# Rescheduling of the token-preparation transposes, group-norm statistics and weight splits around the last band-conv step and the first expert's hidden layer, with part of the hidden split moved from VectorE to ScalarE

A Trainium2 kernel in raw Bass, reviewed for correctness before it was run.

## The reference

~~~python
import numpy as np
import jax
import jax.numpy as jnp
def _softmax(x, axis=-1):
    return jax.nn.softmax(x, axis=axis)
def _gelu(x):
    return jax.nn.gelu(x, approximate=True)
def _silu(x):
    return jax.nn.silu(x)
def _sigmoid(x):
    return jax.nn.sigmoid(x)
def _layernorm(x, axis=-1, eps=1e-05):
    m = jnp.mean(x, axis=axis, keepdims=True)
    v = jnp.var(x, axis=axis, keepdims=True)
    return (x - m) / jnp.sqrt(v + eps)
def _scatter_add(tgt, idx, src, axis=0):
    return tgt.at[idx].add(src)
def _segment_sum(src, seg, n):
    return jax.ops.segment_sum(src, seg, n)
kernel_name = 'mk_conv_preact_d4_conv_nchw8_r4_8d78a8'
def setup_inputs(seed: int=0):
    np.random.seed(seed)
    _w = jnp.asarray
    def _rec_inputs():
        import jax
        import jax.numpy as jnp
        _gk = jax.random.key(seed)
        x = -0.0001546 + 1 * jax.random.normal(jax.random.fold_in(_gk, 1), (4, 8, 256, 256), jnp.float32)
        return x
    x = _rec_inputs()
    def _L0_conv_setup():
        import jax, jax.numpy as jnp
        import numpy as np
        key = jax.random.key(seed)
        k1, k2, k3 = jax.random.split(key, 3)
        x = jax.random.normal(k1, (16, 8, 256, 256), dtype=jnp.float32)
        weight = jax.random.normal(k2, (8, 8, 3, 3), dtype=jnp.float32) * 0.1
        bias = jax.random.normal(k3, (8,), dtype=jnp.float32) * 0.1
        return {'x': x, 'weight': weight, 'bias': bias}
    _L0_conv_all = _L0_conv_setup()
    _L0_conv_in = {k: v for k, v in _L0_conv_all.items() if k in ('weight', 'bias')}
    del _L0_conv_all
    def _L1_conv_setup():
        import jax, jax.numpy as jnp
        import numpy as np
        key = jax.random.key(seed)
        k1, k2, k3 = jax.random.split(key, 3)
        x = jax.random.normal(k1, (16, 8, 256, 256), dtype=jnp.float32)
        weight = jax.random.normal(k2, (8, 8, 3, 3), dtype=jnp.float32) * 0.1
        bias = jax.random.normal(k3, (8,), dtype=jnp.float32) * 0.1
        return {'x': x, 'weight': weight, 'bias': bias}
    _L1_conv_all = _L1_conv_setup()
    _L1_conv_in = {k: v for k, v in _L1_conv_all.items() if k in ('weight', 'bias')}
    del _L1_conv_all
    def _L2_conv_setup():
        import jax, jax.numpy as jnp
        import numpy as np
        B, E, N, D, F = (2, 8, 256, 256, 1024)
        key = jax.random.key(seed)
        k_x, k_w1, k_w2 = jax.random.split(key, 3)
        x = jax.random.normal(k_x, (B, E, N, D), dtype=jnp.float32)
        w1 = jax.random.normal(k_w1, (E, D, F), dtype=jnp.float32) * (1.0 / np.sqrt(D))
        b1 = jnp.zeros((E, F), dtype=jnp.float32)
        w2 = jax.random.normal(k_w2, (E, F, D), dtype=jnp.float32) * (1.0 / np.sqrt(F))
        b2 = jnp.zeros((E, D), dtype=jnp.float32)
        return {'x': x, 'w1': w1, 'b1': b1, 'w2': w2, 'b2': b2}
    _L2_conv_all = _L2_conv_setup()
    _L2_conv_in = {k: v for k, v in _L2_conv_all.items() if k in ('w1', 'b1', 'w2', 'b2')}
    del _L2_conv_all
    def _L3_conv_setup():
        import jax, jax.numpy as jnp
        import numpy as np
        key = jax.random.key(seed)
        k1, k2, k3 = jax.random.split(key, 3)
        x = jax.random.normal(k1, (16, 8, 256, 256), dtype=jnp.float32)
        weight = jax.random.normal(k2, (8, 8, 3, 3), dtype=jnp.float32) * 0.1
        bias = jax.random.normal(k3, (8,), dtype=jnp.float32) * 0.1
        return {'x': x, 'weight': weight, 'bias': bias}
    _L3_conv_all = _L3_conv_setup()
    _L3_conv_in = {k: v for k, v in _L3_conv_all.items() if k in ('weight', 'bias')}
    del _L3_conv_all
    return {'x': x, 'L0_conv_weight': _L0_conv_in['weight'], 'L0_conv_bias': _L0_conv_in['bias'], 'L1_conv_weight': _L1_conv_in['weight'], 'L1_conv_bias': _L1_conv_in['bias'], 'L2_conv_w1': _L2_conv_in['w1'], 'L2_conv_b1': _L2_conv_in['b1'], 'L2_conv_w2': _L2_conv_in['w2'], 'L2_conv_b2': _L2_conv_in['b2'], 'L3_conv_weight': _L3_conv_in['weight'], 'L3_conv_bias': _L3_conv_in['bias']}
def reference(x, L0_conv_weight, L0_conv_bias, L1_conv_weight, L1_conv_bias, L2_conv_w1, L2_conv_b1, L2_conv_w2, L2_conv_b2, L3_conv_weight, L3_conv_bias):
    import jax
    import jax.numpy as jnp
    def _L0_conv_ref(x, weight, bias):
        import jax, jax.numpy as jnp
        import numpy as np
        out = jax.lax.conv_general_dilated(x, weight, window_strides=(1, 1), padding=((1, 1), (1, 1)), dimension_numbers=('NCHW', 'OIHW', 'NCHW'))
        return out + bias[None, :, None, None]
    def _L1_conv_ref(x, weight, bias):
        import jax, jax.numpy as jnp
        import numpy as np
        out = jax.lax.conv_general_dilated(x, weight, window_strides=(1, 1), padding=((1, 1), (1, 1)), dimension_numbers=('NCHW', 'OIHW', 'NCHW'))
        return out + bias[None, :, None, None]
    def _L2_conv_ref(x, w1, b1, w2, b2):
        import jax, jax.numpy as jnp
        import numpy as np
        B, E, N, D, F = (2, 8, 256, 256, 1024)
        h = jnp.einsum('bend,edf->benf', x, w1) + b1[None, :, None, :]
        h = jax.nn.gelu(h, approximate=False)
        out = jnp.einsum('benf,efd->bend', h, w2) + b2[None, :, None, :]
        return out
    def _L3_conv_ref(x, weight, bias):
        import jax, jax.numpy as jnp
        import numpy as np
        out = jax.lax.conv_general_dilated(x, weight, window_strides=(1, 1), padding=((1, 1), (1, 1)), dimension_numbers=('NCHW', 'OIHW', 'NCHW'))
        return out + bias[None, :, None, None]
    def _gn(v, G=4, eps=1e-05):
        B_, C_, H_, W_ = v.shape
        g = v.reshape(B_, G, C_ // G, H_, W_)
        m = jnp.mean(g, axis=(2, 3, 4), keepdims=True)
        s = jnp.var(g, axis=(2, 3, 4), keepdims=True)
        return ((g - m) / jnp.sqrt(s + eps)).reshape(v.shape)
    def _ln_c(v, eps=1e-06):
        m = jnp.mean(v, axis=1, keepdims=True)
        s = jnp.var(v, axis=1, keepdims=True)
        return (v - m) / jnp.sqrt(s + eps)
    def _ln_t(v, eps=1e-05):
        m = jnp.mean(v, axis=-1, keepdims=True)
        s = jnp.var(v, axis=-1, keepdims=True)
        return (v - m) / jnp.sqrt(s + eps)
    def _to_tokens(v):
        B_, C_, H_, W_ = v.shape
        return v.reshape(B_, C_, H_ * W_).transpose(0, 2, 1)
    def _from_tokens(t, like):
        B_, C_, H_, W_ = like.shape
        return t.transpose(0, 2, 1).reshape(B_, C_, H_, W_)
    x = x + _L0_conv_ref(_gn(x), L0_conv_weight, L0_conv_bias)
    x = x + _L1_conv_ref(_gn(x), L1_conv_weight, L1_conv_bias)
    x = x + _L2_conv_ref(_gn(x), L2_conv_w1, L2_conv_b1, L2_conv_w2, L2_conv_b2)
    x = x + _L3_conv_ref(_gn(x), L3_conv_weight, L3_conv_bias)
    return x
_drawn_inputs = setup_inputs
def setup_inputs(seed=0):
    import zlib
    import numpy as np
    out = dict(_drawn_inputs(seed))
    spreads = {'L2_conv_b1': (0.0, 0.284), 'L2_conv_b2': (0.0, 0.1)}
    factors = {}
    for name, (base, spread) in spreads.items():
        noise = np.random.default_rng([zlib.crc32(name.encode()), seed]).standard_normal(out[name].shape)
        drawn = base * np.exp(spread * noise) if base else spread * noise
        out[name] = jnp.asarray(drawn.astype(out[name].dtype))
    for name, factor in factors.items():
        out[name] = (out[name] * factor).astype(out[name].dtype)
    return out
~~~

## The kernel before

This version passed the check below.

Parts that the change does not touch are left out, as marked.

~~~python
from contextlib import ExitStack
import concourse.bass as bass
from concourse import mybir
ALU = mybir.AluOpType
ACT = mybir.ActivationFunctionType
F32 = mybir.dt.float32
F16 = mybir.dt.float16
U32 = mybir.dt.uint32
ds = bass.ds
P = 128
NB, NC, NH, NW = 4, 8, 256, 256
R = 8
W2 = 2
HALF_P = NC * R
NT = NH // R
NJ = NW // W2
IMG = NT * NJ
CH = 512
NCH = IMG // CH
TC = CH // NJ
NPR = NCH // 2
QUAD = 4
NQ = NCH // QUAD
PITCH = NJ + 2
GROUP = 2 * R * W2
EPS = 1e-5
NE, NF = 8, 1024
LAST = NE - 2
ENDING = ((LAST, 0, LAST), (LAST + 1, 0, LAST + 1), (LAST, 1, LAST + 2), (LAST + 1, 1, LAST + 3))
FT = NF // P
DH = W2
NPAIR = NB // 2
NBLK = 2
TOK = NBLK * P
BLOCKS = 2 * NBLK
XS, WS, HS = 64.0, 256.0, 16.0
HK = 48
KH = HK + 1
ABOVE, BELOW, THIRD, DEAL = 0, 1, 2, 3
SIDE, EDGE, CWN = P, P + HALF_P, P + 2 * HALF_P
RING = 5
G_RING = 4
G2_BANK, TR_BANK, STAT_BANK, LAST_STAT_BANK = 4, 6, 5, 6
L3_BANKS = (1, 2, 3, 0, 7, 4, 5)
WARM_UP = 8
WARM_TILES = 14
THIRDS_BY_ACT = ((0, 0), (8, 0), (9, 0), (10, 0), (11, 0))
RSTD_STEPS = 3
HALO_HALF = 128
X0_CUTS = (0, 3, 5, 7, 8)
PRODUCTS = ((0, 0), (1, 0), (0, 1))
def pieces(g):
    if g == 0:
        return [(0, 1), (1, 1), (2, 2), (4, 1), (5, 1), (6, 2)]
    return [(0, 2), (2, 2), (4, 1), (5, 1), (6, 2)]
PIECES = [(g, i, n) for g in range(12) for i, n in pieces(g)]
PIECE_OF = {(g, i + k): m for m, (g, i, n) in enumerate(PIECES) for k in range(n)}
FIRST_PIECE = {g: PIECE_OF[g, 0] for g in range(12)}
ORDER = [("c", g, i) for g in range(8) for i in range(NCH)]
ORDER += [("y", b, i) for b in range(3) for i in range(NCH)]
ORDER += [("c", 8, i) for i in range(QUAD)] + [("y", 3, i) for i in range(QUAD)]
ORDER += [("c", 8, i) for i in range(QUAD, NCH)] + [("y", 3, i) for i in range(QUAD, NCH)]
ORDER += [("c", 9, i) for i in range(NCH)]
ORDER += [("c", g, i) for g in range(10, 12) for i in range(NCH)]
X_NEW_AT = {k: n + 1 for n, k in enumerate(ORDER)}
PREPARED = {(6, 0, 1): (0, 1), (6, QUAD, 0): (2, 3), (6, QUAD, 1): (4, 5),
            (7, 0, 0): (6, 7), (7, 0, 1): (8, 9), (7, QUAD, 0): (10, 11),
            (7, QUAD, 1): (12, 13, 14, 15)}
def stat_of_step(g):
    return g if g < 8 else g + 4
def image_of_step(g):
    return g % 4
SLOTS = 3
SLOT = [g % SLOTS for g in range(8)] + [g % SLOTS for g in range(4)]
HAD = [max((f for f in range(g) if SLOT[f] == SLOT[g]), default=None) for g in range(12)]
USES = [SLOT[:g].count(SLOT[g]) for g in range(12)]
def bass_program(nc, x, consts, ones, cw, w1, w2, yd, out):
    ctx = ExitStack()
    def at(name, offset, shape, dt):
        return nc.alloc_sbuf_tensor_at(name, shape, dt, offset=offset)
    def sem(name):
        return nc.alloc_semaphore(name)
    base = (nc.sbuf_base + 31) // 32 * 32
    X_OFF = base
    XY_OFF = X_OFF + NB * IMG * 4
    XN_OFF = XY_OFF + NB * IMG * 4
    XN_SLOT = 2 * NT * PITCH * 2
    HALO_OFF = XN_OFF + 2 * XN_SLOT
    CW_OFF = HALO_OFF + 2 * XN_SLOT
    SCR_OFF = CW_OFF + 3 * 2 * CWN * 2
    C_OFF = SCR_OFF + 2 * 2 * CH * 4
    X = at("X", X_OFF, [P, NB * IMG], F32)
    XT = at("XT", XY_OFF, [P, NB, DH, NE, 2, TOK], F16)
    YT = at("YT", XY_OFF, [P, NB, NBLK, NE, NW], F32)
    YX = at("YX", XY_OFF, [P, NB * IMG], F32)
    XN = [at(f"XN{s}", XN_OFF + s * XN_SLOT, [P, 2, NT, PITCH], F16) for s in range(2)]
    HALO = [at(f"HALO{s}", HALO_OFF + s * XN_SLOT, [P, 2, NT, PITCH], F16) for s in range(2)]
    THIRD_OFF = XY_OFF + 3 * IMG * 4 - 2 * XN_SLOT
    XN.append(at("XN2", THIRD_OFF, [P, 2, NT, PITCH], F16))
    HALO.append(at("HALO2", THIRD_OFF + XN_SLOT, [P, 2, NT, PITCH], F16))
    HID = [at(f"HID{p}", XN_OFF + p * XN_SLOT, [P, 2, FT, CH], F16) for p in range(NPAIR)]
    W1F = at("W1F", HALO_OFF, [P, DH * NF], F32)
    W1S = at("W1S", HALO_OFF + DH * NF * 4, [P, 2, DH * NF], F16)
    W2F = at("W2F", HALO_OFF + XN_SLOT, [P, FT * NW], F32)
    W2S = at("W2S", HALO_OFF + XN_SLOT + FT * NW * 4, [P, 2, FT * NW], F16)
    YL = at("YL", XY_OFF + 2 * IMG * 4, [P, BLOCKS, NW], F32)
    PRE = at("PRE", XY_OFF + 3 * IMG * 4, [P, NCH, CH], F32)
    PRE3 = at("PRE3", XN_OFF + XN_SLOT, [P, NCH, CH], F32)
    CWF = at("CWF", XY_OFF, [P, 3, CWN], F32)
    CWT = at("CWT", CW_OFF, [P, 2, 3, CWN], F16)
    SCR = at("SCR", SCR_OFF, [P, 2, 2 * CH], F32)
    o = C_OFF
    CONST = at("CONST", o, [P, 2 * P + FT * NE + NJ], F32); o += (2 * P + FT * NE + NJ) * 4
    ST = at("ST", o, [P, 4, NCH, 6], F32); o += 4 * NCH * 6 * 4
    MV = at("MV", o, [P, 16, 2], F32); o += 16 * 2 * 4
    SM = at("SM", o, [P, 16, 5], F32); o += 16 * 5 * 4
    SC = at("SC", o, [P, 16, 2], F32); o += 16 * 2 * 4
    RS = at("RS", o, [P, 8], F32); o += 32
    assert o <= nc.sbuf_usable_end, (o, nc.sbuf_usable_end)
    IDF, GRP, BT = CONST[:, 0:P], CONST[:, P:2 * P], CONST[:, 2 * P:2 * P + FT * NE]
    B2 = CONST[:, 2 * P + FT * NE:]
    HALF = RS[:, 2:3]
    PS = nc.alloc_psum_tensor("PS", [P, 8 * CH], F32)
    def bank(k, p0=0, p1=P):
        if isinstance(k, int):
            return PS[p0:p1, k * CH:(k + 1) * CH]
        return PS[p0:p1, ds(k * CH, CH)]
    def conv_bank(q):
        return q % RING if q < 8 * NCH else L3_BANKS[(q - 8 * NCH) % len(L3_BANKS)]
    def stat_psum(n, col):
        k = STAT_BANK if n < 12 else LAST_STAT_BANK
        return PS[:, k * CH + col:k * CH + col + 1]
    def pre(m):
        return PRE[:, m % NCH] if m < 3 * NCH else PRE3[:, m % NCH]
# ... lines 135 to 143 left out
    def y_last(p, k):
        if p == 0:
            return SCR[:, k // 2, CH + k % 2 * NW:CH + (k % 2 + 1) * NW]
        return YL[:, k]
    def y_image(b):
        return YX[:, (0, 1, 0, 3)[b] * IMG:((0, 1, 0, 3)[b] + 1) * IMG]
    def y_chunk(b, i):
        return y_image(b)[:, i * CH:(i + 1) * CH]
    def load_outputs(queue, b, rows):
        queue.dma_start(y_image(b)[rows], yd[b][rows]).then_inc(y_in[b], 16)
# ... lines 154 to 159 left out
    def x_chunk(b, i, n=1):
        return X[:, b * IMG + i * CH:b * IMG + (i + n) * CH]
    x0_in = [sem(f"x0_in{k}") for k in range(4)]
    x1_in = [sem(f"x1_in{k}") for k in range(2)]
# ... lines 164 to 195 left out
    g1_mm = sem("g1_mm")
    gelu_ok = sem("gelu_ok")
    hid_hi, hid_ok = sem("hid_hi"), sem("hid_ok")
    g2_mm = sem("g2_mm")
    yt_ok = sem("yt_ok")
# ... lines 201 to 228 left out
    def _(sp):
# ... lines 230 to 238 left out
        def halo_half(g, half):
# ... lines 240 to 242 left out
            if half == 0:
                if HAD[g] is not None:
                    sp.wait_ge(conv_mm, 2 * NCH * (HAD[g] + 1))
                sp.wait_ge(pads_ok[s], 1 if g < 8 else 2)
# ... lines 247 to 262 left out
        def store(b, first):
            for i in range(first, first + QUAD, 2):
                sp.wait_ge(x_new, X_NEW_AT["c", 8 + b, i + 1])
                sp.dma_start(out[b][:, i * CH:(i + 2) * CH], x_chunk(b, i, 2)
                             ).then_inc(out_done, 16)
        def store_last(n, k):
# ... lines 269 to 330 left out
        for i in range(NCH):
            sp.wait_ge(x_new, X_NEW_AT["c", 11, i])
            sp.dma_start(out[NB - 1][:, i * CH:(i + 1) * CH], x_chunk(NB - 1, i)
                         ).then_inc(out_done, 16)
        sp.wait_ge(out_done, 16 * (NPR * (NB - 1) + NCH))
    @block.gpsimd
    def _(pool):
# ... lines 338 to 344 left out
        def scale_and_bias(n):
# ... lines 346 to 348 left out
            pool.wait_ge(rstd_ok, RSTD_STEPS * n + 1)
            pool.tensor_scalar(t, r0, r0, SM[:, n, 4:5], ALU.mult, ALU.mult).then_inc(rstd_ok, 1)
            pool.wait_ge(rstd_ok, RSTD_STEPS * n + 2)
            pool.tensor_scalar(SC[:, n, 0:1], t, 1.5 * XS, r0, ALU.add, ALU.mult
                               ).then_inc(rstd_ok, 1)
            pool.wait_ge(rstd_ok, RSTD_STEPS * n + 3)
            pool.tensor_tensor(SC[:, n, 1:2], SM[:, n, 3:4], SC[:, n, 0:1], ALU.mult
                               ).then_inc(norm_ok, 1)
        def low_part(m):
# ... lines 358 to 362 left out
            pool.tensor_tensor(XN[s][:, 1, rows, 1:NJ + 1],
                               SCR[:, m % 2, 0:n * CH].rearrange("p (t j) -> p t j", j=NJ),
                               XN[s][:, 0, rows, 1:NJ + 1], ALU.subtract).then_inc(lo_ok, 1)
        def low_parts(g, first=0, last=None):
            for k in range(len(pieces(g)))[first:last]:
                low_part(FIRST_PIECE[g] + k)
        def pre_chunk(m):
# ... lines 370 to 375 left out
            pool.tensor_scalar(pre(m), x_chunk(b, j), SC[:, 8 + b, 0:1], SC[:, 8 + b, 1:2],
                               ALU.mult, ALU.add).then_inc(pre_ok, 1)
        pool.memset(HALF, -0.5).then_inc(half_ok, 1)
        pool.wait_ge(half_ok, 1)
# ... lines 380 to 383 left out
        pool.wait_ge(cw_whole, 1)
        pool.tensor_tensor(CWT[:, 1].rearrange("p l k -> p (l k)"), SCR[:, 0, 0:3 * CWN],
                           CWT[:, 0].rearrange("p l k -> p (l k)"), ALU.subtract
                           ).then_inc(cw_ok, 1)
# ... lines 388 to 424 left out
    def _(act):
        act.dma_start(CONST[:], consts).then_inc(cst_in, 16)
        act.dma_start(CWF[:].rearrange("p l k -> p (l k)"), cw).then_inc(cw_in, 16)
        for s in range(SLOTS):
            rows = HALO[s][HK:HK + HALF_P + 1:HALF_P, 0].rearrange("p t j -> p (t j)")
            act.wait_ge(zero_ok[s], 2)
            act.dma_start(rows, ones).then_inc(ones_in[s], 16)
        act.wait_ge(half_ok, 1)
        act.activation(RS[:, 3:4], HALF, ACT.Gelu)
        def normalise_piece(m):
            g, i, n = PIECES[m]
            s, b, k = SLOT[g], image_of_step(g), stat_of_step(g)
            src = x_chunk(b, i, n)
            act.activation(XN[s][:, 0, i * TC:(i + n) * TC, 1:NJ + 1],
                           src.rearrange("p (t j) -> p t j", j=NJ), ACT.Identity,
                           bias=SC[:, k, 1:2], scale=SC[:, k, 0:1]).then_inc(hi_ok, 1)
            if m >= 2:
                act.wait_ge(lo_ok, m - 1)
            act.activation(SCR[:, m % 2, 0:n * CH], src, ACT.Identity,
                           bias=SC[:, k, 1:2], scale=SC[:, k, 0:1]).then_inc(xn_ok, 1)
        def slot_free(g):
            act.wait_ge(norm_ok, stat_of_step(g) + 1)
            if HAD[g] is not None:
                s, f = SLOT[g], HAD[g]
                act.wait_ge(conv_mm, 2 * NCH * (f + 1))
                act.wait_ge(halo_a[s], HALO_HALF * USES[g])
                act.wait_ge(halo_b[s], HALO_HALF * USES[g])
            if g == 8:
                act.wait_ge(hid_ok, NE * NPAIR * FT)
            if g in (8, 9):
                act.wait_ge(g2_mm, BLOCKS * (2 * LAST + g - 5))
            if g == 10:
                act.wait_ge(x_new, X_NEW_AT["y", 2, NCH - 1])
                for b in range(2, NB):
                    act.wait_ge(last_out[b], 16 * NBLK)
        def normalise(g):
            slot_free(g)
            for k in range(len(pieces(g))):
                normalise_piece(FIRST_PIECE[g] + k)
        def xt_high(m):
            act.wait_ge(pre_mm, m + 1)
            act.copy(xt_part(m, 0), tr_bank(m)).then_inc(xt_hi, 1)
        def split_high(src, dst, landed, made, e):
            act.wait_ge(landed, 16 * e + 16)
            act.activation(dst[:, 0], src[:], ACT.Copy, scale=WS).then_inc(made, 1)
        def gelu(e, ft, a):
            act.wait_ge(g1_mm, a + 1)
            act.activation(SCR[:, ft % 2, 0:CH], bank(ft % G_RING), ACT.Gelu,
                           bias=BT[:, ds(e * FT + ft, 1)], scale=1.0 / (XS * WS)
                           ).then_inc(gelu_ok, 1)
        def first_hidden():
            for ft in range(FT):
                if ft == 0:
                    act.wait_ge(lo_ok, FIRST_PIECE[8])
                elif ft >= 2:
                    act.wait_ge(hid_ok, ft - 1)
                gelu(0, ft, ft)
                xt_high(2 * NCH + ft)
                if ft == 3:
                    split_high(W2F, W2S, w2_in, w2_hi, 0)
        def hidden(e, p):
            for ft in range(FT):
                act.wait_ge(hid_ok, e * 16 + p * FT + (ft - 1))
                gelu(e, ft, e * 16 + p * FT + ft)
        def next_w1(e):
            act.wait_ge(g1_mm, e * 16)
            split_high(W1F, W1S, w1_in, w1_hi, e)
        def copy_out(to, k, done):
            act.wait_ge(g2_mm, done)
            act.activation(to, bank(G2_BANK + k % 2)[:, 0:NW], ACT.Copy,
                           scale=1.0 / (HS * WS)).then_inc(yt_ok, 1)
        def out_block(e, p, k):
            copy_out(y_tokens(e, p, k), k, e * (NPAIR * BLOCKS) + (p * BLOCKS + k + 1))
        def out_blocks(e):
            for p in range(NPAIR):
                for k in range(BLOCKS):
                    out_block(e, p, k)
        def ending_out(n, k):
            e, p, _ = ENDING[n]
            to = y_last(p, k) if e == NE - 1 else y_tokens(e, p, k)
            copy_out(to, k, BLOCKS * (2 * LAST + n) + k + 1)
        act.wait_ge(cw_in, 16)
        act.activation(CWT[:, 0], CWF[:], ACT.Copy, scale=WS).then_inc(cw_hi, 1)
        act.activation(SCR[:, 0, 0:3 * CWN], CWF[:].rearrange("p l k -> p (l k)"), ACT.Copy,
                       scale=WS).then_inc(cw_whole, 1)
        act.wait_ge(cst_in, 16)
        act.wait_ge(cw_ok, 1)
        slot_free(0)
        for k in range(5):
            normalise_piece(k)
        act.wait_ge(lo_ok, PIECE_OF[0, QUAD] + 1)
        halo_thirds(act, 0, 0, NT // 2, halo_a[0])
        normalise_piece(5)
        for g in range(1, 8):
            normalise(g)
        for m in range(2 * NCH):
            xt_high(m)
            if m == NCH + 1:
                split_high(W1F, W1S, w1_in, w1_hi, 0)
        first_hidden()
        for k, last in enumerate((1, 4, 6, NCH)):
            for j in range((0, 1, 4, 6)[k], last):
                xt_high(3 * NCH + j)
            out_block(0, 0, k)
        hidden(0, 1)
        next_w1(1)
        for k in range(BLOCKS):
            out_block(0, 1, k)
        def expert(e):
            act.wait_ge(g2_mm, e * (NPAIR * BLOCKS))
            split_high(W2F, W2S, w2_in, w2_hi, e)
            with act.Fori(0, NPAIR) as p:
                hidden(e, p)
        with act.Fori(1, LAST) as e:
            expert(e)
# ... lines 540 to 546 left out
        def ending_hidden(k):
# ... lines 548 to 550 left out
            for ft in range(FT):
# ... lines 552 to 554 left out
                if p == 1:
                    act.wait_ge(gelu_ok, a + 1)
                    act.activation(HID[k % 2][:, 0, ft], SCR[:, ft % 2, 0:CH], ACT.Copy, scale=HS
                                   ).then_inc(hid_hi, 1)
                if (k, ft) == (3, 3):
                    act.wait_ge(x_new, X_NEW_AT["y", 0, NCH - 1])
# ... lines 561 to 599 left out
    def _(dve):
# ... lines 601 to 604 left out
        def aggregate(n):
            dve.wait_ge(bn_ok, bn_count[0])
            dve.bn_aggr(MV[:, n], ST[:, n % 4].rearrange("p c s -> p (c s)")
                        ).then_inc(mv_ok, 1)
        def deviation(n):
            dve.wait_ge(mean_mm, n + 1)
            mean = stat_psum(n, 0)
            dve.tensor_tensor(SM[:, n, 0:1], MV[:, n, 0:1], mean, ALU.subtract
                              ).then_inc(dev_ok, 1)
            dve.tensor_scalar(SM[:, n, 3:4], mean, -1.0, None, ALU.mult).then_inc(dev_ok, 1)
            dve.wait_ge(dev_ok, 2 * n + 2)
            dve.scalar_tensor_tensor(out=SM[:, n, 1:2], in0=SM[:, n, 0:1],
                                     scalar=SM[:, n, 0:1], in1=MV[:, n, 1:2],
                                     op0=ALU.mult, op1=ALU.add).then_inc(spread_ok, 1)
        def variance(n):
            dve.wait_ge(var_mm, n + 1)
            dve.tensor_scalar(SM[:, n, 2:3], stat_psum(n, 1), EPS, None, ALU.add
                              ).then_inc(var_ok, 1)
            dve.tensor_scalar(SM[:, n, 4:5], stat_psum(n, 1), EPS, -0.5 * XS, ALU.add, ALU.mult
                              ).then_inc(var_ok, 1)
        def input_stats(b, i):
# ... lines 626 to 630 left out
            else:
                dve.wait_ge(x2_in if b == 2 else x3_in, 16)
            stats_chunk(b, x_chunk(b, i), i)
        def conv_update(g, i):
            q, xc = NCH * g + i, x_chunk(image_of_step(g), i)
            dve.wait_ge(conv_mm, 4 * (q // 2 + 1))
            dve.scalar_tensor_tensor(out=xc, in0=bank(conv_bank(q)), scalar=1.0 / (XS * WS),
                                     in1=xc, op0=ALU.mult, op1=ALU.add).then_inc(x_new, 1)
        def conv_stats(g, i):
            dve.wait_ge(x_new, X_NEW_AT["c", g, i])
            stats_chunk(4 + g, x_chunk(image_of_step(g), i), i)
        def xt_low(m):
            dve.wait_ge(xt_hi, m + 1)
            dve.tensor_tensor(xt_part(m, 1), tr_bank(m), xt_part(m, 0), ALU.subtract
                              ).then_inc(xt_lo, 1)
        def add_outputs(b, i):
            if i == 0:
                dve.wait_ge(y_in[b], 16 * 2 * W2)
            xc = x_chunk(b, i)
            dve.tensor_tensor(xc, y_chunk(b, i), xc, ALU.add).then_inc(x_new, 1)
        def mlp_stats(b, i):
            dve.wait_ge(x_new, X_NEW_AT["y", b, i])
            stats_chunk(12 + b, x_chunk(b, i), i)
        def add_half(b, first):
            for i in range(first, first + QUAD):
                add_outputs(b, i)
            for i in range(first, first + QUAD):
                mlp_stats(b, i)
        def add_bias(e):
            for i in range(NCH):
                xc = X[:, ds(e * IMG - (IMG - i * CH), CH)].rearrange("p (t j) -> p t j", j=NJ)
                dve.tensor_tensor(xc, xc, B2.unsqueeze(1).broadcast_to([P, TC, NJ]), ALU.add
                                  ).then_inc(bias_ok, 1)
        def split_low(src, dst, landed, high, made, e):
            dve.wait_ge(landed, 16 * e + 16)
            dve.wait_ge(high, e + 1)
            dve.scalar_tensor_tensor(out=dst[:, 1], in0=src[:], scalar=WS, in1=dst[:, 0],
                                     op0=ALU.mult, op1=ALU.subtract).then_inc(made, 1)
        for i in range(NCH):
            input_stats(0, i)
        aggregate(0)
        deviation(0)
        variance(0)
        for i in range(NCH):
            input_stats(1, i)
        aggregate(1)
        for n in (1, 2):
            for i in range(NCH):
                input_stats(n + 1, i)
                if i == 0:
                    deviation(n)
                if i == 2:
                    variance(n)
            aggregate(n + 1)
        for g in range(8):
            for i in range(0, NCH, QUAD):
                for m in PREPARED.get((g, i, 0), ()):
                    xt_low(m)
                for k in range(QUAD):
                    conv_update(g, i + k)
                if i > 0:
                    variance(3 + g)
                for m in PREPARED.get((g, i, 1), ()):
                    xt_low(m)
                for k in range(QUAD):
                    conv_stats(g, i + k)
                if i == 0:
                    deviation(3 + g)
                if (g, i) == (7, 0):
                    split_low(W1F, W1S, w1_in, w1_hi, w1_ok, 0)
            aggregate(4 + g)
        def hidden(e, p, extra=None, first=False):
            if not first:
                dve.wait_ge(g2_mm, e * (NPAIR * BLOCKS) + (p * BLOCKS - BLOCKS))
            for ft in range(FT):
                a = e * 16 + (p * FT + ft)
                dve.wait_ge(gelu_ok, a + 1)
                dve.tensor_scalar(HID[p][:, 0, ft], SCR[:, ft % 2, 0:CH], HS, None, ALU.mult
                                  ).then_inc(hid_hi, 1)
                dve.wait_ge(hid_hi, a + 1)
                dve.scalar_tensor_tensor(out=HID[p][:, 1, ft], in0=SCR[:, ft % 2, 0:CH],
                                         scalar=HS, in1=HID[p][:, 0, ft], op0=ALU.mult,
                                         op1=ALU.subtract).then_inc(hid_ok, 1)
                if extra is not None:
                    extra(ft)
        def next_w1(e):
            split_low(W1F, W1S, w1_in, w1_hi, w1_ok, e)
        def w2_parts(e):
            split_low(W2F, W2S, w2_in, w2_hi, w2_ok, e)
        def in_first(ft):
            xt_low(2 * NCH + ft)
            if ft == 3:
                deviation(11)
            if ft == 5:
                variance(11)
                w2_parts(0)
        hidden(0, 0, in_first, first=True)
        for j in range(NCH):
            xt_low(3 * NCH + j)
        dve.wait_ge(pre_mm, NB * NCH)
        hidden(0, 1, first=True)
        next_w1(1)
        dve.wait_ge(pre_ok, NB * NCH)
        with dve.Fori(1, NB + 1) as e:
            w2_parts(e)
            for p in range(NPAIR):
                hidden(e, p)
            next_w1(e + 1)
            add_bias(e)
        w2_parts(NB + 1)
        for p in range(NPAIR):
            hidden(NB + 1, p)
        next_w1(NB + 2)
        def ending_hidden(k, extra=None):
            e, p, load = ENDING[k]
            dve.wait_ge(g2_mm, BLOCKS * (2 * LAST + k - 1))
            for ft in range(FT):
                a = 16 * LAST + FT * k + ft
                if p == 0:
                    dve.wait_ge(gelu_ok, a + 1)
                    dve.tensor_scalar(HID[k % 2][:, 0, ft], SCR[:, ft % 2, 0:CH], HS, None,
                                      ALU.mult).then_inc(hid_hi, 1)
                dve.wait_ge(hid_hi, a + 1)
                dve.scalar_tensor_tensor(out=HID[k % 2][:, 1, ft], in0=SCR[:, ft % 2, 0:CH],
                                         scalar=HS, in1=HID[k % 2][:, 0, ft], op0=ALU.mult,
                                         op1=ALU.subtract).then_inc(hid_ok, 1)
                if extra is not None:
                    extra(ft)
        def in_third(ft):
            if ft == 5:
                dve.wait_ge(bias_ok, NB * NCH)
            if ft >= 5:
                add_outputs(0, ft - 5)
        def in_fourth(ft):
            if ft == 0:
                deviation(12)
            if ft == 2:
                variance(12)
            if ft >= 2:
                add_outputs(1, ft - 2)
        for n in range(2):
            w2_parts(LAST + n)
            ending_hidden(n)
            next_w1(LAST + n + 1)
        w2_parts(LAST + 2)
        ending_hidden(2, in_third)
        next_w1(LAST + 3)
        for i in range(3, QUAD):
            add_outputs(0, i)
        for i in range(QUAD):
            mlp_stats(0, i)
        add_half(0, QUAD)
        aggregate(12)
        w2_parts(LAST + 3)
        ending_hidden(3, in_fourth)
        for i in range(6, NCH):
# ... lines 787 to 789 left out
        aggregate(13)
        deviation(13)
        add_outputs(2, 0)
        add_outputs(2, 1)
# ... lines 794 to 800 left out
        def last_updates(g, i, n):
            for k in range(QUAD):
                conv_update(g, i + k)
                if n is not None and k == 1:
                    deviation(n)
                if n is not None and k == 3:
                    variance(n)
        last_updates(8, 0, 14)
# ... lines 809 to 818 left out
    def _(pe):
# ... lines 820 to 829 left out
        def centre(g, i):
# ... lines 831 to 835 left out
            elif tail >= 0:
                pe.wait_ge(gelu_ok, NE * NPAIR * FT)
                if tail >= 5:
                    pe.wait_ge(yt_ok, NE * NPAIR * BLOCKS)
# ... lines 840 to 849 left out
        def sides(g, i, part, w, signal=None):
            s, l, k = SLOT[g], g // 4, conv_bank(NCH * g + i)
            rows, last = slice(i * TC, (i + 1) * TC), signal is conv_mm
            odd = pe.matmul(bank(k, HALF_P, P), CWT[0:HALF_P, w, l, SIDE:EDGE],
                            XN[s][0:HALF_P, part, rows, 2:NJ + 2], start=False, stop=last)
            even = pe.matmul(bank(k, 0, HALF_P), CWT[HALF_P:P, w, l, SIDE:EDGE],
                             XN[s][HALF_P:P, part, rows, 0:NJ], start=False, stop=last)
            if signal is not None:
                even.then_inc(signal, 1)
                odd.then_inc(signal, 1)
        def halo(g, i, part, w, signal=None):
            s, l, k = SLOT[g], g // 4, conv_bank(NCH * g + i)
            rows, last = slice(i * TC, (i + 1) * TC), signal is conv_mm
            kh = KH if part == 0 else HK
            even = pe.matmul(bank(k, 0, HALF_P), CWT[0:kh, w, l, EDGE:CWN],
                             HALO[s][0:kh, part, rows, 0:NJ], start=False, stop=last)
            odd = pe.matmul(bank(k, HALF_P, P), CWT[HALF_P:HALF_P + kh, w, l, EDGE:CWN],
                            HALO[s][HALF_P:HALF_P + kh, part, rows, 0:NJ],
                            start=False, stop=last)
            if signal is not None:
                even.then_inc(signal, 1)
                odd.then_inc(signal, 1)
        def tiles(g, i0):
# ... lines 873 to 875 left out
            for a, b, signal in ((0, 1, cross_mm), (2, 3, cross_mm),
                                 (1, 0, conv_mm), (3, 2, conv_mm)):
                if signal is conv_mm:
                    crossed += 4
                    pe.wait_ge(cross_mm, crossed)
# ... lines 881 to 883 left out
        def before_step(g):
# ... lines 885 to 888 left out
            pe.wait_ge(ones_in[SLOT[g]], 16 if g < 8 else 32)
        def pre_transposes(m):
            pe.wait_ge(pre_ok, m + 1)
            if m >= 2:
# ... lines 893 to 898 left out
        def hidden(e, p, between=None, part_of_end=None):
            for ft in range(FT):
                if part_of_end is None:
                    a, load = e * 16 + (p * FT + ft), e
                else:
                    a, load = 16 * LAST + FT * part_of_end + ft, ENDING[part_of_end][2]
                if isinstance(e, int) and a < G_RING:
                    pe.wait_ge(x_new, X_NEW_AT["c", 7, NCH - G_RING + a])
                else:
                    pe.wait_ge(gelu_ok, a - (G_RING - 1))
                if ft == 0:
                    pe.wait_ge(w1_ok, load + 1)
                    if isinstance(e, int) and e == 0:
                        pe.wait_ge(xt_lo, 2 * NCH * (p + 1))
                n = 0
                for h in range(DH):
                    for part, w in ((0, 0), (1, 0), (0, 1)):
                        if isinstance(e, int):
                            rhs = XT[:, 2 * p:2 * p + 2, h, e, part]
                        else:
                            rhs = XT[:, 2 * p:2 * p + 2, h, ds(e, 1), part].rearrange(
                                "p b e k -> p b (e k)")
                        mm = pe.matmul(
                            bank(ft % G_RING),
                            W1S[:, w, h * NF + ft * P:h * NF + (ft + 1) * P],
                            rhs, start=(n == 0), stop=(n == 3 * DH - 1))
                        n += 1
                mm.then_inc(g1_mm, 1)
                if between is not None:
                    between(ft)
        def output(e, p, k, between=None, part_of_end=None):
            if part_of_end is None:
                done, ready = e * (NPAIR * BLOCKS) + (p * BLOCKS + k), e * 16 + p * FT
                load, slot = e, p
            else:
                done, ready = BLOCKS * (2 * LAST + part_of_end) + k, 16 * LAST + FT * part_of_end
                load, slot = ENDING[part_of_end][2], part_of_end % 2
            if isinstance(e, int) and BLOCKS * (NPAIR * e + p) + k < 2:
                pe.wait_ge(var_ok, 2 * 12)
            else:
                pe.wait_ge(yt_ok, done - 1)
            tokens = slice(k * P, (k + 1) * P)
            to = bank(G2_BANK + k % 2)
            for ft in range(FT):
                if k == 0:
                    pe.wait_ge(hid_ok, ready + (ft + 1))
                if ft == 0 and k == 0:
                    pe.wait_ge(w2_ok, load + 1)
                for part, w in PRODUCTS:
                    mm = pe.matmul(to[:, 0:NW], HID[slot][:, part, ft, tokens],
                                   W2S[:, w, ft * NW:(ft + 1) * NW],
                                   start=(ft == 0 and part == w),
                                   stop=(ft == FT - 1 and w == 1))
                if ft == FT - 1:
                    mm.then_inc(g2_mm, 1)
                if between is not None:
                    between(k * FT + ft)
        def expert(e):
            for p in range(NPAIR):
                hidden(e, p)
            for p in range(NPAIR):
                for k in range(BLOCKS):
                    output(e, p, k)
        pe.wait_ge(cst_in, 16)
        group_mean(0)
        group_variance(0)
        for _ in range(WARM_UP):
            pe.matmul(PS[:, 0:P], GRP, IDF, start=True, stop=True)
        for g in range(8):
            before_step(g)
            for i in range(0, NCH, QUAD):
                for k in range(QUAD):
                    centre(g, i + k)
                    if (g, i, k) in ((0, 0, 1), (0, 0, 3)):
                        group_mean((k + 1) // 2)
                        group_variance((k + 1) // 2)
                        for _ in range(WARM_TILES // 2):
                            pe.matmul(bank(TR_BANK), CWT[:, 0, 0, 0:P], XN[0][:, 0, 0:TC, 1:NJ + 1],
                                      start=True, stop=True)
                if i > 0:
                    group_mean(3 + g)
                for m in PREPARED.get((g, i, 0), ()):
                    pre_transposes(m)
                tiles(g, i)
                if i > 0:
                    group_variance(3 + g)
                for m in PREPARED.get((g, i, 1), ()):
                    pre_transposes(m)
        def in_first_hidden(ft):
            pre_transposes(2 * NCH + ft)
            if ft == 3:
                group_mean(11)
            if ft == 5:
                group_variance(11)
        def in_first_output(n):
            steps = [4, 8, 10, 14, 18, 20, 24, 26]
            if n in steps:
                pre_transposes(3 * NCH + steps.index(n))
        hidden(0, 0, in_first_hidden)
        for k in range(BLOCKS):
            output(0, 0, k, in_first_output)
        hidden(0, 1)
        for k in range(BLOCKS):
            output(0, 1, k)
        with pe.Fori(1, LAST) as e:
            expert(e)
        def in_fourth_hidden(ft):
            if ft == 1:
                group_mean(12)
            if ft == 3:
                group_variance(12)
        def in_fourth_output(n):
            if n == 3 * FT + 6:
                group_mean(13)
        for n, (e, p, _) in enumerate(ENDING):
            hidden(e, p, in_fourth_hidden if n == 3 else None, n)
            for k in range(BLOCKS):
                output(e, p, k, in_fourth_output if n == 3 else None, n)
        for g in range(8, 12):
            before_step(g)
            for i in range(0, NCH, QUAD):
                for k in range(QUAD):
                    if g < 10 and i + k == NCH - 1:
                        group_mean(g + 6)
                    centre(g, i + k)
                    if (g, i, k) == (8, 0, 0):
                        group_variance(13)
                if g < 10 and i > 0:
                    group_variance(g + 6)
                tiles(g, i)
    ctx.close()
CONVS = ("L0", "L1", "L3")
def conv_bands(np, weights, biases):
    bands = np.zeros((3, P, CWN), np.float32)
    for l in range(3):
        taps = weights[l].transpose(1, 2, 3, 0)
        centre = np.zeros((W2, NC, R, W2, NC, R), np.float32)
        side = np.zeros((W2, NC, R, NC, R), np.float32)
        for ro in range(R):
            for ri in range(max(0, ro - 1), min(R, ro + 2)):
                for wo in range(W2):
                    for wi in range(W2):
                        centre[wi, :, ri, wo, :, ro] = taps[:, ri - ro + 1, wi - wo + 1]
                side[0, :, ri, :, ro] = taps[:, ri - ro + 1, 2]
                side[1, :, ri, :, ro] = taps[:, ri - ro + 1, 0]
        edge = np.zeros((W2, HALF_P, NC, R), np.float32)
        for wo in range(W2):
            for below in range(2):
                ro, ky = (R - 1, 2) if below else (0, 0)
# ... lines 1048 to 1057 left out
def kernel(**inputs):
# ... lines 1059 to 1079 left out
    t = {name: nc.dram_tensor(name, a.shape, F16 if name == "ones" else F32,
                              kind="ExternalInput").ap() for name, a in arrays.items()}
    out = nc.dram_tensor("out", (NB, P, IMG), F32, kind="ExternalOutput").ap()
    yd = nc.dram_tensor("yd", (NB, P, IMG), F32, kind="Internal").ap()
# ... lines 1084 to 1088 left out
~~~

## The change

The change shortens the passage from the second convolution into the expert MLP. `PREPARED` gets a third place inside a quad, so that transposes are spread among the centre matmuls. In steps 6 and 7 the group-norm deviation runs before the chunk statistics, and step 7's first-quad statistics wait until the `W1` split is done. In the first hidden pass, ScalarE makes the fp16 high part for the second half of the `ft` steps to relieve VectorE. The `W2` split and the statistics of image 3 also come earlier in that pass.

~~~diff
--- before.py
+++ after.py
@@ -62,11 +62,11 @@
 ORDER += [("c", 8, i) for i in range(QUAD, NCH)] + [("y", 3, i) for i in range(QUAD, NCH)]
 ORDER += [("c", 9, i) for i in range(NCH)]
 ORDER += [("c", g, i) for g in range(10, 12) for i in range(NCH)]
 X_NEW_AT = {k: n + 1 for n, k in enumerate(ORDER)}
-PREPARED = {(6, 0, 1): (0, 1), (6, QUAD, 0): (2, 3), (6, QUAD, 1): (4, 5),
-            (7, 0, 0): (6, 7), (7, 0, 1): (8, 9), (7, QUAD, 0): (10, 11),
-            (7, QUAD, 1): (12, 13, 14, 15)}
+PREPARED = {(6, 0, 2): (0, 1), (6, QUAD, 1): (2, 3), (6, QUAD, 2): (4, 5),
+            (7, 0, 1): (6, 7), (7, 0, 2): (8, 9), (7, QUAD, 0): (10, 11),
+            (7, QUAD, 1): (12, 13), (7, QUAD, 2): (14, 15)}
 def stat_of_step(g):
     return g if g < 8 else g + 4
 def image_of_step(g):
     return g % 4
@@ -478,10 +478,14 @@
                     act.wait_ge(lo_ok, FIRST_PIECE[8])
                 elif ft >= 2:
                     act.wait_ge(hid_ok, ft - 1)
                 gelu(0, ft, ft)
+                if ft >= FT // 2:
+                    act.wait_ge(gelu_ok, ft + 1)
+                    act.activation(HID[0][:, 0, ft], SCR[:, ft % 2, 0:CH], ACT.Copy, scale=HS
+                                   ).then_inc(hid_hi, 1)
                 xt_high(2 * NCH + ft)
-                if ft == 3:
+                if ft == 1:
                     split_high(W2F, W2S, w2_in, w2_hi, 0)
         def hidden(e, p):
             for ft in range(FT):
                 act.wait_ge(hid_ok, e * 16 + p * FT + (ft - 1))
@@ -683,31 +687,36 @@
                     variance(n)
             aggregate(n + 1)
         for g in range(8):
             for i in range(0, NCH, QUAD):
-                for m in PREPARED.get((g, i, 0), ()):
-                    xt_low(m)
+                for place in range(2):
+                    for m in PREPARED.get((g, i, place), ()):
+                        xt_low(m)
                 for k in range(QUAD):
                     conv_update(g, i + k)
                 if i > 0:
                     variance(3 + g)
-                for m in PREPARED.get((g, i, 1), ()):
+                for m in PREPARED.get((g, i, 2), ()):
                     xt_low(m)
-                for k in range(QUAD):
-                    conv_stats(g, i + k)
-                if i == 0:
+                if i == 0 and g >= 6:
                     deviation(3 + g)
                 if (g, i) == (7, 0):
                     split_low(W1F, W1S, w1_in, w1_hi, w1_ok, 0)
+                else:
+                    for k in range(0 if g < 7 else -QUAD, QUAD):
+                        conv_stats(g, i + k)
+                if i == 0 and g < 6:
+                    deviation(3 + g)
             aggregate(4 + g)
         def hidden(e, p, extra=None, first=False):
             if not first:
                 dve.wait_ge(g2_mm, e * (NPAIR * BLOCKS) + (p * BLOCKS - BLOCKS))
             for ft in range(FT):
                 a = e * 16 + (p * FT + ft)
-                dve.wait_ge(gelu_ok, a + 1)
-                dve.tensor_scalar(HID[p][:, 0, ft], SCR[:, ft % 2, 0:CH], HS, None, ALU.mult
-                                  ).then_inc(hid_hi, 1)
+                if extra is None or ft < FT // 2:
+                    dve.wait_ge(gelu_ok, a + 1)
+                    dve.tensor_scalar(HID[p][:, 0, ft], SCR[:, ft % 2, 0:CH], HS, None, ALU.mult
+                                      ).then_inc(hid_hi, 1)
                 dve.wait_ge(hid_hi, a + 1)
                 dve.scalar_tensor_tensor(out=HID[p][:, 1, ft], in0=SCR[:, ft % 2, 0:CH],
                                          scalar=HS, in1=HID[p][:, 0, ft], op0=ALU.mult,
                                          op1=ALU.subtract).then_inc(hid_ok, 1)
@@ -718,13 +727,14 @@
         def w2_parts(e):
             split_low(W2F, W2S, w2_in, w2_hi, w2_ok, e)
         def in_first(ft):
             xt_low(2 * NCH + ft)
+            if ft == 2:
+                deviation(11)
             if ft == 3:
-                deviation(11)
-            if ft == 5:
+                w2_parts(0)
+            if ft == 4:
                 variance(11)
-                w2_parts(0)
         hidden(0, 0, in_first, first=True)
         for j in range(NCH):
             xt_low(3 * NCH + j)
         dve.wait_ge(pre_mm, NB * NCH)
@@ -968,28 +978,31 @@
             before_step(g)
             for i in range(0, NCH, QUAD):
                 for k in range(QUAD):
                     centre(g, i + k)
+                    if k == 1:
+                        for m in PREPARED.get((g, i, 0), ()):
+                            pre_transposes(m)
                     if (g, i, k) in ((0, 0, 1), (0, 0, 3)):
                         group_mean((k + 1) // 2)
                         group_variance((k + 1) // 2)
                         for _ in range(WARM_TILES // 2):
                             pe.matmul(bank(TR_BANK), CWT[:, 0, 0, 0:P], XN[0][:, 0, 0:TC, 1:NJ + 1],
                                       start=True, stop=True)
                 if i > 0:
                     group_mean(3 + g)
-                for m in PREPARED.get((g, i, 0), ()):
+                for m in PREPARED.get((g, i, 1), ()):
                     pre_transposes(m)
                 tiles(g, i)
                 if i > 0:
                     group_variance(3 + g)
-                for m in PREPARED.get((g, i, 1), ()):
+                for m in PREPARED.get((g, i, 2), ()):
                     pre_transposes(m)
         def in_first_hidden(ft):
             pre_transposes(2 * NCH + ft)
-            if ft == 3:
+            if ft == 2:
                 group_mean(11)
-            if ft == 5:
+            if ft == 4:
                 group_variance(11)
         def in_first_output(n):
             steps = [4, 8, 10, 14, 18, 20, 24, 26]
             if n in steps:
~~~

## The check

The check is the build for the chip, then a run in the instruction-level simulator with its race detector on. The run must end, and the outputs must be finite and agree with the reference within bounds. The ways it can end:

A. it passes
B. a data race: two accesses to the same memory (SBUF, PSUM or DRAM) that nothing orders, a PSUM bank conflict among them
C. a semaphore race: a wait that different increments can meet, or an increment or clear that is not ordered with a wait and can change what the wait sees
D. deadlock or hang: instructions wait on each other for ever, whether the build finds the cycle, the simulator stops, or the run times out
E. NaN or inf turns up in an output or on the way
F. wrong values: finite, but they differ from the reference by more than the check allows
G. a read of memory that was never written or still holds another tile's data, or an access out of bounds
H. the build refuses the kernel: no space, an operand or instruction that the hardware rules do not allow, or a check of the builder such as low-precision accumulation
I. the chip stops the program with an error

## The review, before the run

**Transposes and `PREPARED`.** All m from 0 to 15 still appear once and in order on PE, ACT and DVE.
- Only m = 10..13 move earlier on PE. 10 and 11 now follow `centre(7, 5)`, and 12 and 13 come before `tiles(7, 4)`.
- DVE runs `xt_low(8)`, `xt_low(9)`, `deviation(10)`, the `W1` split, then `xt_low(10..13)`.
- `deviation(10)` needs `group_mean(10)`, which sits behind transposes 10 and 11 and centres 6 and 7. Assuming two transpose banks, those transposes need only `xt_low(8)` and `xt_low(9)`. The centres need `conv_update(7, 1)` and `(7, 2)`. All of these come earlier on DVE, so there is no cycle.
- Transposes 12 and 13 need `xt_low(10)` and `xt_low(11)`, which precede `conv_update(7, 4)`. This is safe.
- The Pool order is not shown. A cycle would need `scale_and_bias(10)` to precede `pre_chunk(13)`, which is unlikely because statistic 10 serves m = 16 onwards.

**Banks.** Conv uses q % 5 (banks 0 to 4), statistics use bank 5, and the transposes start at `TR_BANK` = 6. The first hidden banks 0..3 match q = 60..63, guarded by `X_NEW_AT["c", 7, 4 + a]`. Safe.

**Statistics.**
- For g = 7, `range(-QUAD, QUAD)` at i = 4 covers chunks 0..7 once; i = 0 takes the split instead. `aggregate(11)` still follows all eight.
- `group_mean(11)` at ft 2 pairs with `deviation(11)` at ft 2, and `group_variance(11)` at ft 4 with `variance(11)` at ft 4. The transposes in front of them need from DVE only earlier `xt_low` calls. Safe.

**`W2` split.** ACT makes `w2_hi` at ft 1 and DVE consumes it at ft 3. `w2_in` still guards the reuse of HALO1. Safe.

**SCR and HID data.** For ft ≥ 4, ACT waits on its own `gelu_ok` before copying, and DVE waits on `hid_hi`. Overwriting SCR waits for `hid_ok` at ft − 1. HID[0] overlays XN0, whose last readers precede `g1_mm` in PE order. Safe in itself.

**`hid_hi`, the least trusted place.** The semaphore now has two producers within one pass: DVE for ft 0..3 and ACT for ft 4..7. At ft = 3 DVE issues `tensor_scalar(HID[p][:, 0, 3], ...)` with an increment, then `dve.wait_ge(hid_hi, a + 1)`, which is ≥ 4. That wait is meant to cover its own write.

ACT's first increment is at ft = 4. Before it, ACT has only these waits:
- `act.wait_ge(hid_ok, ft - 1)`, which is ≥ 3. This proves only that DVE finished ft = 2, when `hid_hi` is 3.
- `g1_mm` ≥ 5. PE reaches this after `gelu_ok` ≥ 1, transposes 16..19 and `group_mean(11)`. Transpose 19 needs about `xt_low(17)`, which belongs to DVE's ft = 1.
- `gelu_ok` ≥ 5, which is ACT's own.

None of these comes after DVE's ft = 3 `tensor_scalar`. After raising `hid_ok` to 3, DVE still runs `xt_low(18)` and `deviation(11)` before that instruction. ACT needs one gelu and one copy of 512 columns. ACT may therefore raise `hid_hi` from 3 to 4 first.

DVE's wait for 4 can then be met by ACT's increment while DVE's own high part is in flight. The following `scalar_tensor_tensor` reads `HID[p][:, 0, ft]`. The Trainium skill (VectorE page) says consecutive DVE instructions do not make a read after write safe without a semaphore. Even if timing favours DVE, ACT's increment is not ordered after DVE's wait.

The older shared use in `ending_hidden` differs. There the producer changes only between whole passes, and PE's `output` waits for every `hid_ok` of the earlier pass before the next `g1_mm`. Here all eight ft steps precede any `output`. Waiting for `hid_ok` ≥ 4 before ACT's first copy, or a separate semaphore, would close the gap.

**Numerics.** ACT `Copy` with scale 16 replaces a multiply by 16. The low part is computed against the stored high part, so the split stays consistent.

Chances: A 8%, B 5%, C 79%, D 4%, E 1%, F 1%, G 1%, H 1%, I 0%.

Forecast: C

## The result

The version failed with a semaphore race.

~~~text
SemaphoreRace: Activation (I-1210) increments semaphore 157:hid_hi from 4 to 5 and is not ordered after DVE (I-2301)'s wait for it >= 4, which can be met by DVE (I-2299) (incremented it to 4) and also by this update: on hardware the wait may pass after either.
~~~

## The repair

A later version passed the same check. Against the failing version:

~~~diff
--- before.py
+++ after.py
@@ -475,18 +475,20 @@
         def first_hidden():
             for ft in range(FT):
                 if ft == 0:
                     act.wait_ge(lo_ok, FIRST_PIECE[8])
                 elif ft >= 2:
                     act.wait_ge(hid_ok, ft - 1)
                 gelu(0, ft, ft)
                 if ft >= FT // 2:
                     act.wait_ge(gelu_ok, ft + 1)
+                    if ft == FT // 2:
+                        act.wait_ge(hid_ok, ft)
                     act.activation(HID[0][:, 0, ft], SCR[:, ft % 2, 0:CH], ACT.Copy, scale=HS
                                    ).then_inc(hid_hi, 1)
                 xt_high(2 * NCH + ft)
                 if ft == 1:
                     split_high(W2F, W2S, w2_in, w2_hi, 0)
         def hidden(e, p):
             for ft in range(FT):
                 act.wait_ge(hid_ok, e * 16 + p * FT + (ft - 1))
                 gelu(e, ft, e * 16 + p * FT + ft)
~~~

## Why

In the first hidden pass, `hid_hi` gained a second producer halfway through. Before the change, VectorE alone raised it there. After it, VectorE raises it for ft 0 to 3 under `if extra is None or ft < FT // 2:`. ScalarE raises it for ft 4 to 7 under `if ft >= FT // 2:`. One counter, waited on by value, now depends on which engine moves first.

With e = 0 and p = 0, a equals ft, so VectorE's `dve.wait_ge(hid_hi, a + 1)` asks for 4 only at ft = 3. No other trip asks for that value. The wait is meant to cover VectorE's own ft = 3 `tensor_scalar`, which raises the count from 3 to 4. ScalarE's first increment is the ft = 4 copy, the fifth increment in the intended order. This matches the message: Activation goes from 4 to 5, and a DVE update made the 4. In the simulated run VectorE was first; the fault is that nothing forces it to be.

Before its ft = 4 copy, ScalarE's closest wait on VectorE is `act.wait_ge(hid_ok, ft - 1)`, which is ≥ 3. That proves only that ft = 2 was finished. After raising `hid_ok` to 3, VectorE still runs `in_first(2)`, which is `xt_low(18)` and `deviation(11)`, and then the ft = 3 `tensor_scalar`. Meanwhile ScalarE can run gelu 4, pass its own `gelu_ok` ≥ 5, and copy. ScalarE's matmul input, `g1_mm` ≥ 5, comes from PE. The printed PE code in front of it shows no wait on VectorE's ft = 3 work, although a few wait lines there are left out. So three VectorE increments plus one from ScalarE can make 4, and the wait passes without VectorE's fourth.

The repair adds, for ft = 4 only, `act.wait_ge(hid_ok, ft)`, which is `hid_ok` ≥ 4. VectorE alone raises `hid_ok`, so 4 means the ft = 3 `scalar_tensor_tensor` has completed. That instruction comes after the wait for `hid_hi` ≥ 4. ScalarE's increment is therefore ordered after the wait and can no longer meet it. This is a real cure, because it closes the interleaving itself.

One guard is enough. For ft 4 to 7 the increments all come from ScalarE in order, and VectorE waits for 5 to 8 in turn. VectorE's next increments, in `hidden(0, 1)`, come after its own wait for 8. The new wait stands after `gelu(0, ft, ft)`, so gelu 4 can still overlap VectorE's ft = 3 work. It makes no cycle, because that work needs gelu 3 and earlier work only.

These two lines are the whole repair. The new `PREPARED` places, the moved deviation and statistics, and the earlier `W2` split stay as they were and pass, so none of them had to change; the moved `deviation(11)` lies in the window described above but does not open it. A separate semaphore for ScalarE's half would also separate the producers (not run).

The run does not show how often ScalarE would get ahead on hardware, nor whether any value would change.

## On a chip

It could do harm: if ScalarE's copy raises `hid_hi` to 4 first, VectorE may read `HID[p][:, 0, ft]` while its own write of it is in flight, and the low part for ft = 3 could be wrong with no error. This rests on the code and on the Trainium skill's VectorE page, which reports stale same-engine reads on trn2 when no semaphore separates producer and consumer. How likely the timing is was not run.

## The review in hindsight

The review named the semaphore, the two producers and the exact wait that the tool reported, and it chose the right letter. The deciding step was reading `act.wait_ge(hid_ok, ft - 1)` as a number: at ft = 4 it is 3, which "proves only that DVE finished ft = 2". It then looked for any other path from VectorE's ft = 3 to ScalarE's copy and found none. Its proposed wait for `hid_ok` ≥ 4 is the line the repair added.

It also compared the case with `ending_hidden`, where producers change only between passes, and gave the reason that use is ordered. That kept it from treating the older pattern as proof that the new one was safe.

One sentence is not exact: "Before it, ACT has only these waits". The list leaves out `act.wait_ge(pre_mm, m + 1)` in `xt_high`, called for m = 16 to 19 before the copy, the `w2_in` wait in `split_high`, and the `lo_ok` wait at ft = 0. By the review's own tracing of transpose 19, the `pre_mm` waits reach back no later than about `xt_low(17)`, `w2_in` counts a load, and `lo_ok` counts Pool's low parts of the earlier conv steps, so the conclusion stands.

## What to carry to other kernels

When part of a loop's work moves to another engine but keeps the same semaphore, find the last wait that belongs to the old producer and the first increment of the new one. Write both as numbers and look for a wait that puts the increment after that wait. A buffer-reuse wait that leaves the previous trip unfinished can protect its own buffer and still leave the count ambiguous. One guard at the handover, on a semaphore that only the waiting engine raises after its wait, was enough here.
